# A change to a kernel

A Trainium2 kernel in raw Bass. Each change is traced through the code before it is run; then its result is given, and at the end why.

## The inputs

The reference program's inputs, by name, type and shape:

~~~text
L0_attn_x: float32 [4, 512, 128]
L0_attn_w_qkv: float32 [384, 128]
L0_attn_b_qkv: float32 [384]
L0_attn_w_out: float32 [128, 128]
L0_attn_b_out: float32 [128]
L0_ffn_Wg: float32 [128, 8]
L0_ffn_W1: float32 [8, 128, 256]
L0_ffn_b1: float32 [8, 256]
L0_ffn_W2: float32 [8, 256, 128]
L0_ffn_b2: float32 [8, 128]
L0_c: float32 [4, 128]
L0_wmod: float32 [128, 768]
L1_attn_Wq: float32 [128, 128]
L1_attn_Wk: float32 [128, 128]
L1_attn_Wv: float32 [128, 128]
L1_attn_Wo: float32 [128, 128]
L1_attn_bo: float32 [128]
L1_attn_betas: float32 [1, 4, 1, 1]
L1_attn_mem: float32 [4, 32, 32]
L1_attn_z: float32 [4, 32, 1]
L1_ffn_Wqkv: float32 [6, 128, 3072]
L1_ffn_q_scale: float32 [6, 64]
L1_ffn_k_scale: float32 [6, 64]
L1_ffn_Wo: float32 [6, 1024, 128]
L1_ffn_ln_g: float32 [6, 128]
L1_ffn_ln_b: float32 [6, 128]
L1_ffn_W1: float32 [6, 128, 682]
L1_ffn_b1: float32 [6, 682]
L1_ffn_W2: float32 [6, 341, 128]
L1_ffn_b2: float32 [6, 128]
L1_c: float32 [4, 128]
L1_wmod: float32 [128, 768]
~~~

## The kernel

This version passes the check below. Parts that the changes do not touch are left out, as marked.

~~~python
import math
from contextlib import ExitStack
import numpy as np
import concourse.bass as bass
from concourse import mybir
F32 = mybir.dt.float32
F32R = mybir.dt.float32r
BF16 = mybir.dt.bfloat16
ALU = mybir.AluOpType
ACT = mybir.ActivationFunctionType
AX = mybir.AxisListType
P = 128
B = 4
S = 512
T = S // P
EPS = 1e-5
BIG = -1e30
# ... lines 18 to 20 left out
DEPTH, HL, DL, WIN = 6, 16, 64, 32
INNER = HL * DL
PAIRS = HL // 2
DI = int(P * 4 * 2 / 3)
CH = [(0, P), (P, P), (2 * P, DI - 2 * P)]
FFC = len(CH)
GW = 32
G = P // GW
# ... lines 29 to 31 left out
def shape_constants():
# ... lines 33 to 36 left out
    alibi = np.where(d <= 0, d, BIG).astype(f)
    causal = np.where(d <= 0, 0.0, BIG).astype(f)
# ... lines 39 to 42 left out
    first = ok & ~((p[:, None] < WIN) & (j < WIN))
    wmask = np.stack([np.where(ok, 0.0, BIG), np.where(first, 0.0, BIG)], 1).astype(f)
    half = np.arange(0, DL, 2, dtype=f)
# ... lines 46 to 50 left out
    power = (t - S // 2) / f(WIN // 2)
# ... lines 52 to 63 left out
class Chain:
    def __init__(self, eng, sem, base=0):
        self.eng, self.sem, self.base, self.n = eng, sem, base, 0
# ... lines 67 to 69 left out
    def mark(self, ins):
        ins.then_inc(self.sem, 1)
        self.n += 1
    def settle(self):
        self.eng.wait_ge(self.sem, self.base + self.n)
DVE_A = 64
def build(nc, ins, out):
    ctx = ExitStack()
# ... lines 78 to 89 stand in the diff
        rot = sb("rot", [P, 4, T, DL])
        rev = sb("rev", [P, T, NE])
# ... lines 92 to 100 left out
        cw = sb("cw", [P, 3, 2, B])
        modT = sb("modT", [P, B, NMOD])
        gsgn = sb("gsgn", [P, B, NMOD])
        gneg = sb("gneg", [P, B, NMOD])
# ... lines 105 to 111 stand in the diff
        qks = sb("qks", [P, 2, DEPTH, DL])
        lcol = sb("lcol", [P, DEPTH, 9])
        lcur = sb("lcur", [P, 9])
        rtab = sb("rtab", [P, 4, T, DL])
# ... lines 116 to 128 stand in the diff
        Qm = nc.alloc_sbuf_tensor_at("Qm", [P, 2, S], F32R, offset=slab_at + 8 * G * S)
        ARENA = 27504
        arena = sb("arena", [P, ARENA])
        class Area:
            def __init__(self):
                self.at = 0
# ... lines 135 to 169 left out
        wmod = setup.take(2, 6 * P)
        rt = a.take(12, T * NE)
# ... lines 172 to 178 stand in the diff
        ss = a.take(2, 2 * HL).rearrange("p k (h u) -> p k h u", u=2)
        rr = a.take(2, HL)
        Vt = a.take(T, INNER)
        qT = a.take(PAIRS, P)
        kT = a.take(PAIRS, WIN + S)
# ... lines 184 to 191 left out
        fa = a.take(FFC, S)
        V2 = slab[:, 0:G * INNER].rearrange("p (b w f) -> p b w f", b=2, w=G)
        On = slab[:, G * INNER:(G + 1) * INNER]
        pj = ctx.enter_context(nc.psum_tensor("pj", [P, 2, S], F32))
        tr = ctx.enter_context(nc.psum_tensor("tr", [P, 2, S], F32))
        sc = ctx.enter_context(nc.psum_tensor("sc", [P, 2, S], F32))
        oo = ctx.enter_context(nc.psum_tensor("oo", [P, 2, S], F32))
# ... lines 199 to 204 left out
        ld_q, ld_k, ld_v, ld_wo, ld_ff = sem("ld_q"), sem("ld_k"), sem("ld_v"), sem("ld_wo"), sem("ld_ff")
        st_out = sem("st_out")
        dve_c, pool_c = sem("dve_c"), sem("pool_c")
        zeroed, passed = sem("zeroed"), sem("passed")
# ... lines 209 to 225 left out
        lg_mm, lg_sub, lg_exp, routed, s_tr, s_ev = (
            sem("lg_mm"), sem("lg_sub"), sem("lg_exp"), sem("routed"), sem("s_tr"), sem("s_ev"))
# ... lines 228 to 234 stand in the diff
            sem("qk_tr"), sem("qk_cp"), sem("sc_mm"), sem("t_sub"), sem("e_exp"), sem("ri_ok"))
        e_tr, on_ok, on_tr = sem("e_tr"), sem("on_ok"), sem("on_tr")
        v2_in = (sem("v2_even"), sem("v2_odd"))
        pt_cp, o_mm, o_cp, wo_mm, y_att, xs_f = (
            sem("pt_cp"), sem("o_mm"), sem("o_cp"), sem("wo_mm"), sem("y_att"), sem("xs_f"))
        w1_mm, gelu_ev, ff_ev, w2_mm, y_ff = (
            sem("w1_mm"), sem("gelu_ev"), sem("ff_ev"), sem("w2_mm"), sem("y_ff"))
        lnb_in, lnb_var, lnb_rstd, lnb_norm, lnb_back, lnb_out = (
            sem("lnb_in"), sem("lnb_var"), sem("lnb_rstd"), sem("lnb_norm"), sem("lnb_back"), sem("lnb_out"))
        wmask_ok = sem("wmask_ok")
        lc_ok = sem("lc_ok")
# ... lines 246 to 250 left out
        LNB = (lnb_in, lnb_var, lnb_rstd, lnb_norm, lnb_back, lnb_out, lnb_bn, lnb_ag)
        LNA_BANKS = [(tr[:, 0], tr[:, 1]) if i in (0, 7) else (sc[:, 1], oo[:, 1]) if i in (3, 4)
# ... lines 253 to 258 stand in the diff
                eng.wait_ge(s_, v_)
        def apart(eng):
            eng.sem_inc(passed, 1)
        block = ctx.enter_context(nc.Block())
        N_CONST = []
# ... lines 264 to 288 stand in the diff
                sp.dma_start(dst, src, allow_slow_non_contiguous=True).then_inc((ld_const, ld_late)[late], 16)
                N_CONST.append(late)
            load(ident[:, :], ins["ident"])
# ... lines 292 to 299 left out
            sp.wait_ge(zeroed, 1)
            for j in range(2):
                for c in range(3):
                    load(bst[c * GW:(c + 1) * GW, 0, j, :],
                         ins["L0_attn_b_qkv"][j * P:(j + 1) * P].rearrange("(g r) -> r g", g=G))
            load(bv[:, :], ins["L0_attn_b_qkv"][2 * P:3 * P].partition_broadcast(P))
# ... lines 306 to 312 stand in the diff
                sp.dma_start(xtok, x_v[bass.ds(b, 1)].rearrange("a p t k -> (a p) t k")).then_inc(ld_x, 16)
            load_x(0)
            load(wg[:, :], ins["L0_ffn_Wg"], 1)
            load(mw1, ins["L0_ffn_W1"].rearrange("e k h -> k e h"), 1)
            load(mw2, ins["L0_ffn_W2"].rearrange("e (c k) n -> k e c n", c=2), 1)
            for c in range(2):
                load(mb1[:, :, c], ins["L0_ffn_b1"][:, c * P:(c + 1) * P].rearrange("e k -> k e"), 1)
# ... lines 320 to 326 stand in the diff
                load(memz[h * D1:(h + 1) * D1, P + h:P + h + 1], ins["L1_attn_z"][h], 1)
            load(wmask[:, :, :], ins["wmask"], 1)
            load(rot[:, :, :, :], ins["rot"], 1)
# ... lines 330 to 333 left out
            for k, (o, n) in enumerate(CH):
                for part_ in range(2):
                    load(lcol[0:n, :, 3 + 3 * part_ + k],
                         ins["L1_ffn_b1"][:, part_ * DI + o:part_ * DI + o + n].rearrange("l k -> k l"), 1)
# ... lines 338 to 350 stand in the diff
                sp.dma_start(wo[:, :, :], w_v[bass.ds(l, 1)].rearrange("a k p n -> (a k) p n")
                             ).then_inc(ld_wo, 16)
            def ff_weights(l):
                wait(sp, w2_mm, l * B)
                apart(sp)
                sp.dma_start(w1[:, :], ins["L1_ffn_W1"][bass.ds(l, 1)].rearrange("a k n -> (a k) n")
                             ).then_inc(ld_ff, 16)
                for k, (o, n) in enumerate(CH):
                    sp.dma_start(w2[0:n, k, :],
                                 ins["L1_ffn_W2"][bass.ds(l, 1), o:o + n, :].rearrange("a k n -> (a k) n")
                                 ).then_inc(ld_ff, 16)
            def windows(g, t):
                sp.wait_ge(v_cp, g * 2 + 2)
                apart(sp)
                wait(sp, o_mm, g - 1)
                apart(sp)
                for u in range(2):
                    f = slice(u * S, (u + 1) * S)
                    for w in range(1, G):
                        sp.dma_start(V2[u * DL:(u + 1) * DL, t % 2, w, :],
                                     Vt[(w - 1) * WIN:(w + 1) * WIN, t, f]).then_inc(v2_in[t % 2], 16)
                    sp.dma_start(V2[u * DL + WIN:(u + 1) * DL, t % 2, 0, :], Vt[0:WIN, t, f]
                                 ).then_inc(v2_in[t % 2], 16)
                    if t > 0:
# ... lines 375 to 391 stand in the diff
            run_slots(sp, slot)
            out_v = out.rearrange("b (t p) k -> b p t k", p=P)
            with sp.Fori(0, B) as b:
                sp.wait_ge(f_cp, b + 1)
                sp.dma_start(out_v[bass.ds(b, 1)].rearrange("a p t k -> (a p) t k"), xn[:, :, :]
                             ).then_inc(st_out, 16)
            sp.wait_ge(st_out, 16 * B)
# ... lines 399 to 404 left out
        def _(pe):
            def mm(o, l, r, start=True, stop=True, **k):
                return nc.tensor.matmul(o, l, r, start=start, stop=stop, **k)
            def tp(o, i):
                return nc.tensor.transpose(o, i, ident[0:i.shape[0], 0:i.shape[0]])
            def norm_in(sems, bank, src):
                for t in range(T):
                    last = tp(bank[:, t * P:(t + 1) * P], src[:, t * P:(t + 1) * P])
                last.then_inc(sems[0], 1)
            def norm_back(sems, bank, k):
                pe.wait_ge(sems[3], k + 1)
                for t in range(T):
                    last = tp(bank[:, t * P:(t + 1) * P], xn[:, t, :])
                last.then_inc(sems[4], 1)
# ... lines 419 to 579 left out
            def project(g, t, c):
                if c < 2:
# ... lines 582 to 588 stand in the diff
                    pr = 4 * (j % 2) + u
                    last = tp(tr[:, j % 2, u * P:(u + 1) * P], ra[:, t % 2, j // 2, pr * P:(pr + 1) * P])
# ... lines 591 to 596 left out
            def turn_out(g, j):
                pe.wait_ge(on_ok, g + 1)
# ... lines 599 to 602 left out
            def window_scores(g, t, u):
                pe.wait_ge(qk_cp, g * 4 + 4)
                wait(pe, t_sub, g)
# ... lines 606 to 616 left out
            def values(n, g, t):
# ... lines 618 to 620 left out
                wait(pe, on_ok, g)
# ... lines 622 to 630 left out
            def ff_up(m, k):
                o, w = CH[k]
# ... lines 633 to 651 stand in the diff
                    for j in range(2):
                        if c_:
                            pe.wait_ge(qk_cp, g * 4 - 4 + j + 1)
                        else:
                            pe.wait_ge(o_cp, g * 2 - 6 + j + 1)
                        turn_probs(g - 2, j)
                def turn_q():
                    for j in range(2):
                        if isinstance(g, int) and g == 2:
                            pe.wait_ge(qk_cp, 2 + j + 1)
                        wait(pe, o_cp, g * 2 - 6 + j + 1)
                        turn(g - 1, t - 1, j)
                def turn_k():
                    for j in range(2):
                        if d_:
                            pe.wait_ge(pt_cp, g * 2 - 4 + j + 1)
                        else:
                            pe.wait_ge(qk_cp, g * 4 - 4 + j + 1)
                        turn(g - 1, t - 1, 2 + j)
                def out_():
                    for j in range(2):
                        if c_:
# ... lines 674 to 752 stand in the diff
            with pe.Fori(0, B) as b:
                pe.wait_ge(x_fin, b + 1)
# ... lines 755 to 759 left out
        def _(ve):
            v = nc.vector
            def ln_stats(sems, bank, k):
                ve.wait_ge(sems[0], k + 1)
                for t in range(T):
                    last = v.bn_stats(stats[:, t, :], bank[:, t * P:(t + 1) * P])
                last.then_inc(sems[6], 1)
                ve.wait_ge(sems[6], k + 1)
                apart(ve)
                for t in range(T):
                    last = v.bn_aggr(mv[:, t, :], stats[:, t, :])
                last.then_inc(sems[7], 1)
                ve.wait_ge(sems[7], k + 1)
                v.tensor_scalar(rstd[:, :], mv[:, :, 1], EPS, None, ALU.add).then_inc(sems[1], 1)
            def ln_apply(sems, bank, k):
                ve.wait_ge(sems[2], k + 1)
                for t in range(T):
                    last = v.tensor_scalar(xn[:, t, :], bank[:, t * P:(t + 1) * P], mv[:, t, 0:1],
                                           rstd[:, t:t + 1], ALU.subtract, ALU.mult)
                last.then_inc(sems[3], 1)
# ... lines 780 to 1012 left out
            def clamp(g, k):
                ve.wait_ge(ss_ok, g * 4 + 2 * k + 2)
                wait(ve, qk_rdy, g * 2 - 2 + k + 1)
                apart(ve)
                v.tensor_reduce(rr[:, k, :], ss[:, k, :, :], AX.X, ALU.max).then_inc(r_ok, 1)
            def soft1(g):
# ... lines 1019 to 1022 left out
                v.tensor_tensor(Tm.rearrange("p (a u) b -> p u a b", u=2),
                                sc[:, :, :].rearrange("p u (a b) -> p u a b", b=2 * WIN),
                                mx.rearrange("p (u a) -> p u a", u=2).unsqueeze(3)
                                .broadcast_to([P, 2, PAIRS, 2 * WIN]), ALU.subtract).then_inc(t_sub, 1)
            def soft2(g):
                ve.wait_ge(e_exp, g + 1)
                v.tensor_reduce(sm, Ex, AX.X, ALU.add).then_inc(sm_ok, 1)
                ve.wait_ge(sm_ok, g + 1)
                v.reciprocal(ri, sm).then_inc(ri_ok, 1)
            def weighted(g):
                ve.wait_ge(ri_ok, g + 1)
                wait(ve, on_tr, g * 2)
                ve.wait_ge(o_mm, g + 1)
                apart(ve)
                v.tensor_tensor(On.rearrange("p (a u d) -> p u a d", u=2, d=DL),
# ... lines 1038 to 1043 stand in the diff
                    v.tensor_tensor(rtab[:, 2 * k], rot[:, 2 * k], qv.broadcast_to([P, T, DL]), ALU.mult)
                    for u in range(2):
                        h_ = slice(u * DL // 2, (u + 1) * DL // 2)
                        o_ = slice((1 - u) * DL // 2, (2 - u) * DL // 2)
                        last = v.tensor_tensor(rtab[:, 2 * k + 1, :, h_], rot[:, 2 * k + 1, :, h_],
                                               qks[:, k, bass.ds(l, 1), o_].broadcast_to([P, T, DL // 2]),
                                               ALU.mult)
                last.then_inc(tabs, 1)
                ve.wait_ge(tabs, l + 1)
                apart(ve)
            def ff_gate(m, k):
                w = CH[k][1]
                ve.wait_ge(gelu_ev, m * FFC + k + 1)
# ... lines 1057 to 1115 stand in the diff
                ch = Chain(ve, dve_c, b * 2 + dve_setup + B // 2 * DVE_A)
                wait(ve, f_tr, b)
                ch.do(v.tensor_copy(mcur[:, 0:1, :], modT[:, bass.ds(b, 1), :]))
                ch.do(v.tensor_scalar(tmp[:, :], YT[:, bass.ds(b * S, S)], mcur[:, 0, 6 + GB:7 + GB], None,
                                      ALU.mult))
                v.tensor_tensor(xcur[:, 0, :], XT[:, bass.ds(b * S, S)], tmp[:, :], ALU.add).then_inc(x_fin, 1)
                ve.wait_ge(f_tr, b + 1)
                wait(ve, st_out, b * 16)
# ... lines 1124 to 1128 left out
        def _(ac):
            def act(o, i, f, **k):
                return nc.scalar.activation(o, i, f, **k)
# ... lines 1132 to 1134 left out
            def ln_finish(sems, bank, k, scale, bias, dst):
                ac.wait_ge(sems[4], k + 1)
                act(dst, bank, ACT.Identity, scale=scale, bias=bias).then_inc(sems[5], 1)
            def norm_end(p, i):
                c_, s_ = LN_COLS[i // 2]
# ... lines 1140 to 1148 left out
            def attention(p, k, u_):
# ... lines 1150 to 1193 left out
                act(oTs, tr[:, 0], ACT.Copy).then_inc(of_ev, 1)
# ... lines 1195 to 1208 left out
            with ac.Fori(0, B // 2) as p:
                ac.wait_ge(mod_cur, p + 1)
                norm_end(p, 0)
                for k in range(2):
                    attention(p, k, 0)
                    attention(p, k, 1)
                    if k == 0:
                        ac.wait_ge(ld_late, n_late)
                        experts(p, 0)
# ... lines 1218 to 1229 stand in the diff
            def copy_v(g, t, c):
                ac.wait_ge(pj_mm, g * 6 + c + 5)
                act(Vt[:, t, :].rearrange("p (u a d) -> p a u d", u=2, d=DL)[:, 4 * c:4 * c + 4],
                    pj[:, c].rearrange("p (a u d) -> p a u d", u=2, d=DL), ACT.Copy).then_inc(v_cp, 1)
            def take_qk_part(g, t, j):
# ... lines 1235 to 1238 left out
                act(dst, src, ACT.Copy).then_inc(qk_cp, 1)
            def take_probs(g, j):
                ac.wait_ge(e_tr, g * 2 + j + 1)
                if j == 0:
                    wait(ac, o_mm, g)
                act(PT[:, 4 * j:4 * j + 4, :], tr[:, j].rearrange("p (a b) -> p a b", b=P), ACT.Copy
                    ).then_inc(pt_cp, 1)
            def take_out(g, t, j):
                ac.wait_ge(on_tr, g * 2 + j + 1)
                act(oT[:, 4 * j:4 * j + 4, t * P:(t + 1) * P], tr[:, j].rearrange("p (a b) -> p a b", b=P),
                    ACT.Copy).then_inc(o_cp, 1)
            def gelu(m, k):
                w = CH[k][1]
# ... lines 1252 to 1263 stand in the diff
                    ac.wait_ge(t_sub, g)
                    wait(ac, e_tr, g * 2 - 2)
# ... lines 1266 to 1279 stand in the diff
                    square(g, 1)
# ... lines 1281 to 1328 stand in the diff
            p_ = nc.gpsimd
            ch = Chain(gp, pool_c)
            p_.memset(bst[:, :, :, :], 0.0).then_inc(zeroed, 1)
            p_.memset(memz[:, :], 0.0).then_inc(zeroed, 1)
            p_.memset(lcol[:, :, :], 0.0).then_inc(zeroed, 1)
            ch.do(p_.memset(half_neg[:, :], -0.5))
            gp.wait_ge(ld_const, n_const)
            def power(sems, k):
                gp.wait_ge(sems[1], k + 1)
                p_.tensor_tensor(rstd[:, :], rstd[:, :], half_neg[:, 0:T], ALU.pow).then_inc(sems[2], 1)
            def mask_heads(p, u_):
                b, hb, sbs, gb, ab, li = places(p, 0, u_)
                for h in range(H0):
# ... lines 1342 to 1344 left out
                    gp.wait_ge(st_lo, ab * 2 * G + 2 * g_ + 1)
                    if h >= 2:
                        gp.wait_ge(scores, (hb + h - 1) * T)
# ... lines 1348 to 1350 left out
            with gp.Fori(0, B // 2) as p:
                power(LNA, p * 8)
                mask_heads(p, 0)
                mask_heads(p, 1)
# ... lines 1355 to 1361 stand in the diff
                gp.wait_ge(rot_ev, g * 4 + 2 * k + 2)
                r_ = ra[:, t % 2, k, :]
                p_.tensor_tensor(r_, r_, rb[:, k, :], ALU.add).then_inc(sum_ok, 1)
                gp.wait_ge(r_ok, g * 2 + k + 1)
                p_.tensor_tensor(rr[:, k, :], rr[:, k, :], half_neg[:, 0:HL], ALU.pow).then_inc(pow_ok, 1)
                gp.wait_ge(sum_ok, g * 2 + k + 1)
                gp.wait_ge(pow_ok, g * 2 + k + 1)
# ... lines 1369 to 1382 stand in the diff
        'L1_attn_Wv', 'L1_attn_Wo', 'L1_attn_bo', 'L1_attn_betas', 'L1_attn_mem', 'L1_attn_z',
        'L1_ffn_Wqkv', 'L1_ffn_q_scale', 'L1_ffn_k_scale', 'L1_ffn_Wo', 'L1_ffn_ln_g', 'L1_ffn_ln_b',
# ... lines 1385 to 1398 left out
~~~

## The check

Each version is built for the chip and then run in the instruction-level simulator with its race detector on. The run must end, and the outputs must be finite and agree with the reference within bounds. A version can fail by a data race, a semaphore race, a deadlock, NaN or inf, wrong values, a read of memory that it has not written, or a refusal by the build. The simulator fills memory that was never written with NaN and refuses most reads of bytes that still belong to an earlier tile.

## Change 1, to the kernel above

~~~diff
--- before.py
+++ after.py
@@ -78,12 +78,15 @@
     with ctx:
         def sb(name, shape, dt=F32):
             return ctx.enter_context(nc.sbuf_tensor(name, shape, dt))
+        def here():
+            return (nc.sbuf_base + 31) // 32 * 32
         def sem(name):
             return ctx.enter_context(nc.semaphore(name))
         ident = sb("ident", [P, P])
         identb = sb("identb", [P, P], BF16)
-        alibi = sb("alibi", [P, S])
-        causal = sb("causal", [P, S])
+        biases_at = here()
+        biases = sb("biases", [P, 2, S])
+        alibi, causal = biases[:, 0, :], biases[:, 1, :]
         hm = sb("hm", [P, GW // D0])
         wmask = sb("wmask", [P, 2, 2 * WIN])
         wmaskb = sb("wmaskb", [P, 2, 2 * WIN], BF16)
@@ -105,7 +108,11 @@
         mcur = sb("mcur", [P, 2, NMOD])
         memz = sb("memz", [P, P + H1])
         beta = sb("beta", [P, 3, H1])
-        wqkv = sb("wqkv", [P, 3 * INNER])
+        wqkv_at = here()
+        wqkv = sb("wqkv", [P, 3, INNER])
+        w_lo = nc.alloc_sbuf_tensor_at("w_lo", [P, 3, INNER], F32R, offset=wqkv_at)
+        w_hi = (sb("wq_hi", [P, INNER], F32R), sb("wk_hi", [P, INNER], F32R),
+                nc.alloc_sbuf_tensor_at("wv_hi", [P, INNER], F32R, offset=biases_at))
         wo = sb("wo", [P, PAIRS, P])
         w1 = sb("w1", [P, 2 * DI])
         w2 = sb("w2", [P, FFC, P])
@@ -116,13 +123,17 @@
         XT = sb("XT", [P, B * S])
         YT = sb("YT", [P, B * S])
         xcur = sb("xcur", [P, 2, S])
+        hT_at = here()
         hT = sb("hT", [P, 2, S])
+        xs_lo = nc.alloc_sbuf_tensor_at("xs_lo", [P, S], F32R, offset=hT_at + 4 * S)
         xn = sb("xn", [P, T, P])
         stats = sb("stats", [P, T, 6])
         mv = sb("mv", [P, T, 2])
         rstd = sb("rstd", [P, T])
+        tmp_at = here()
         tmp = sb("tmp", [P, S])
-        slab_at = nc.sbuf_base
+        xs_hi = nc.alloc_sbuf_tensor_at("xs_hi", [P, S], F32R, offset=tmp_at)
+        slab_at = here()
         slab = sb("slab", [P, (2 * G + 2) * S])
         Qst = nc.alloc_sbuf_tensor_at("Qst", [P, G, S], F32R, offset=slab_at)
         Kst = nc.alloc_sbuf_tensor_at("Kst", [P, G, S], F32R, offset=slab_at + 4 * G * S)
@@ -172,7 +183,7 @@
         rs4 = a.take(6, T)
         sT = a.take(S)
         a = Area()
-        xsA, xsF, hB = tmp, xcur[:, 0, :], hT[:, 0, :]
+        xsF, hB = xcur[:, 0, :], hT[:, 0, :]
         ra = a.take(2, 2 * INNER).rearrange("p r (k n) -> p r k n", k=2)
         rb = a.take(2, INNER)
         sq = a.take(2, S)
@@ -228,7 +239,8 @@
         m_h, m_relu, m_bc, m_sc, m_y = (
             sem("m_h"), sem("m_relu"), sem("m_bc"), sem("m_sc"), sem("m_y"))
         y_in = sem("y_in")
-        xs_a, tabs = sem("xs_a"), sem("tabs")
+        xs_h, xs_m, xs_l, tabs = sem("xs_h"), sem("xs_m"), sem("xs_l"), sem("tabs")
+        wh_ok, wl_ok = (sem("wq_h"), sem("wk_h"), sem("wv_h")), (sem("wq_l"), sem("wk_l"), sem("wv_l"))
         pj_mm, sq_ev, rot_ev, ss_ok, qk_rdy, v_cp = (
             sem("pj_mm"), sem("sq_ev"), sem("rot_ev"), sem("ss_ok"), sem("qk_rdy"), sem("v_cp"))
         qk_tr, qk_cp, sc_mm, t_sub, e_exp, ri_ok = (
@@ -253,6 +265,7 @@
                      else (oo[:, 0], oo[:, 1]) for i in range(8)]
         LN_COLS = ((CA, SA), (CB, SB), (6 + CA, 6 + SA), (6 + CB, 6 + SB))
         FFB = (sc, tr, oo)
+        LD_W = (ld_q, ld_k, ld_v)
         LNB_BANKS = (oo[:, 0], oo[:, 1])
         def wait(eng, s_, v_):
             if not (isinstance(v_, int) and v_ <= 0):
@@ -264,25 +277,34 @@
         NB = DEPTH * B
         NTILE = NB * T
         class Slot:
-            def __init__(self, n, t, l, b, m, lm=None, ym=None, new=True, c_=True, d_=True):
-                self.args = (n, t, new, c_, d_, m, lm)
-                self.l, self.b, self.ym = l, b, ym
-                self.starts = new and t == 0 and isinstance(b, int)
-                self.later = new and isinstance(b, int) and not isinstance(l, int)
+            def __init__(self, l, b, t):
+                self.l, self.b, self.t = l, b, t
+                self.n = l * B + b
+                self.g = self.n * T + t
+                first, last = isinstance(l, int) and l == 0, isinstance(l, int) and l == DEPTH
+                self.later = not isinstance(l, int)
+                self.new = not last
+                self.c_ = t < 1 and b == 0 if last else not (first and b == 0 and t < 1)
+                self.d_ = t < 2 and b == 0 if last else not (first and b == 0 and t < 2)
+                self.m1 = None if (first and b < 1) or (last and b > 0) else self.n - 1
+                self.m2 = None if first and b < 2 else self.n - 2
+                self.l1 = l if b >= 1 else l - 1
+                self.l2 = l if b >= 2 else l - 1
+                self.y0, self.y1, self.y2 = ((b - k) % B * S for k in range(3))
+                self.ahead = None if last or (b == B - 1 and isinstance(l, int) and l == DEPTH - 1) else (b + 1) % B * S
         def run_slots(eng, slot):
+            tiles = [(b, t) for b in range(B) for t in range(T)]
+            for b, t in tiles[:-1]:
+                slot(Slot(0, b, t))
+            with eng.Fori(1, DEPTH) as l:
+                slot(Slot(l - 1, *tiles[-1]))
+                for b, t in tiles[:-1]:
+                    slot(Slot(l, b, t))
+            slot(Slot(DEPTH - 1, *tiles[-1]))
             for t in range(T):
-                slot(Slot(0, t, 0, 0, m=None, c_=t >= 1, d_=t >= 2))
-            with eng.Fori(1, B) as b:
-                for t in range(T):
-                    slot(Slot(b, t, 0, b, m=b - 1, lm=0, ym=b - 1))
-            with eng.Fori(1, DEPTH) as l:
-                for t in range(T):
-                    slot(Slot(l * B, t, l, 0, m=l * B - 1, lm=l - 1, ym=B - 1))
-                with eng.Fori(1, B) as b:
-                    for t in range(T):
-                        slot(Slot(l * B + b, t, l, b, m=l * B + b - 1, lm=l, ym=b - 1))
-            for t in range(T):
-                slot(Slot(NB, t, DEPTH, 0, m=NB - 1, lm=DEPTH - 1, ym=B - 1, new=False, c_=t < 1, d_=t < 2))
+                slot(Slot(DEPTH, 0, t))
+            for t in range(2):
+                slot(Slot(DEPTH, 1, t))
         @block.sync
         def _(sp):
             def load(dst, src, late=0):
@@ -306,7 +328,7 @@
             load(bout[:, 0:1], ins["L0_attn_b_out"].unsqueeze(1))
             load(bout[:, 1:2], ins["L1_attn_bo"].unsqueeze(1))
             load(hm[:, :], ins["hm"])
-            load(alibi[:, :], ins["alibi"])
+            load(alibi, ins["alibi"])
             x_v = ins["L0_attn_x"].rearrange("b (t p) k -> b p t k", p=P)
             def load_x(b):
                 sp.wait_ge(x_tr, b + 1)
@@ -320,7 +342,7 @@
             load(mb2[:, :], ins["L0_ffn_b2"], 1)
             load(rev[:, :, :], ins["rev"], 1)
             load_x(1)
-            load(causal[:, :], ins["causal"], 1)
+            load(causal, ins["causal"], 1)
             sp.wait_ge(zeroed, 3)
             for h in range(H1):
                 load(memz[h * D1:(h + 1) * D1, h * D1:(h + 1) * D1], ins["L1_attn_mem"][h], 1)
@@ -338,13 +360,12 @@
             with sp.Fori(2, B) as b:
                 load_x(b)
             w_v = ins["L1_ffn_Wo"].rearrange("l (p k) n -> l k p n", k=P)
-            def qkv_weights(l):
-                for k, s_ in enumerate((ld_q, ld_k, ld_v)):
-                    wait(sp, pj_mm, l * (6 * T * B) - 4 + 2 * k if not (isinstance(l, int) and l == 0) else 0)
-                    apart(sp)
-                    sp.dma_start(wqkv[:, k * INNER:(k + 1) * INNER],
-                                 ins["L1_ffn_Wqkv"][bass.ds(l, 1), :, k * INNER:(k + 1) * INNER]
-                                 .rearrange("a k n -> (a k) n")).then_inc(s_, 16)
+            def qkv_weights(l, k):
+                wait(sp, pj_mm, (l * (T * B) - 1) * 6 + 2 + 2 * k)
+                apart(sp)
+                sp.dma_start(wqkv[:, k, :],
+                             ins["L1_ffn_Wqkv"][bass.ds(l, 1), :, k * INNER:(k + 1) * INNER]
+                             .rearrange("a k n -> (a k) n")).then_inc(LD_W[k], 16)
             def wo_weights(l):
                 wait(sp, wo_mm, l * (2 * B))
                 apart(sp)
@@ -375,17 +396,21 @@
                         sp.dma_start(V2[u * DL:u * DL + WIN, t % 2, 0, :], Vt[P - WIN:P, t - 1, f]
                                      ).then_inc(v2_in[t % 2], 16)
             def slot(s_):
-                n, t, new, c_, d_, m, lm = s_.args
-                g = n * T + t
-                if s_.later and t == 0:
-                    qkv_weights(s_.l)
-                if c_:
+                l, b, t, g = s_.l, s_.b, s_.t, s_.g
+                if s_.later and b == 0 and t == 0:
+                    qkv_weights(l, 2)
+                if s_.c_:
                     windows(g - 1, (t - 1) % T)
-                if s_.later and t == 2:
-                    wo_weights(s_.l)
-                if s_.later and t == 3:
-                    ff_weights(s_.l)
-            qkv_weights(0)
+                if s_.later and b == 0 and t == 2:
+                    wo_weights(l)
+                if s_.later and b == 1 and t == 1:
+                    ff_weights(l)
+                if s_.ahead is not None and b == B - 1 and t == T - 1:
+                    qkv_weights(l + 1, 0)
+                    qkv_weights(l + 1, 1)
+            for k in range(3):
+                sp.dma_start(wqkv[:, k, :], ins["L1_ffn_Wqkv"][0, :, k * INNER:(k + 1) * INNER]
+                             ).then_inc(LD_W[k], 16)
             wo_weights(0)
             ff_weights(0)
             sp.wait_ge(zeroed, 7)
@@ -582,7 +607,11 @@
                     wait(pe, v_cp, g * 2 - 1 + c)
                 else:
                     pe.wait_ge(rot_ev, g * 4 + c - 1)
-                mm(pj[:, c % 2], xsA[:, t * P:(t + 1) * P], wqkv[:, c * S:(c + 1) * S]).then_inc(pj_mm, 1)
+                x_, w_ = slice(t * P, (t + 1) * P), slice(c % 2 * S, (c % 2 + 1) * S)
+                k = c // 2
+                mm(pj[:, c % 2], xs_hi[:, x_], w_hi[k][:, w_], stop=False)
+                mm(pj[:, c % 2], xs_hi[:, x_], w_lo[:, k, w_], start=False, stop=False)
+                mm(pj[:, c % 2], xs_lo[:, x_], w_hi[k][:, w_], start=False).then_inc(pj_mm, 1)
             def turn(g, t, j):
                 pe.wait_ge(qk_rdy, g * 2 + j // 2 + 1)
                 for u in range(4):
@@ -633,19 +662,19 @@
                 mm(FFB[k][0:w, 0], w1[:, DI + o:DI + o + w], hB)
                 mm(FFB[k][0:w, 1], w1[:, o:o + w], hB).then_inc(w1_mm, 1)
             def slot(s_):
-                n, t, new, c_, d_, m, lm = s_.args
-                g = n * T + t
+                l, b, t, n, g = s_.l, s_.b, s_.t, s_.n, s_.g
+                new, c_, d_, m1, m2 = s_.new, s_.c_, s_.d_, s_.m1, s_.m2
                 n2, t2 = (n, t - 2) if t >= 2 else (n - 1, t + 2)
-                ff = m is not None
+                tiles = g - 2 if new or b == 0 and t < 3 else NTILE
                 def values_():
-                    if ff and t == 0:
-                        pe.wait_ge(y_ff, m + 1)
-                    if ff and t == 1:
-                        pe.wait_ge(y_att, m * 2 + 1)
-                    if ff and t == 2:
-                        pe.wait_ge(y_att, m * 2 + 2)
-                    if ff and t == 3:
-                        pe.wait_ge(lnb_out, m + 1)
+                    if t == 0 and m1 is not None:
+                        pe.wait_ge(y_att, m1 * 2 + 1)
+                    if t == 1 and m2 is not None:
+                        pe.wait_ge(y_ff, m2 + 2)
+                    if t == 2 and m1 is not None:
+                        pe.wait_ge(y_att, m1 * 2 + 2)
+                    if t == 3 and m1 is not None:
+                        pe.wait_ge(lnb_out, m1 + 1)
                     values(n2, g - 2, t2)
                 def turn_probs_():
                     pe.wait_ge(e_exp, g - 1)
@@ -674,79 +703,82 @@
                             pe.wait_ge(qk_cp, g * 4 - 4 + 2 + j + 1)
                         else:
                             pe.wait_ge(pt_cp, g * 2 - 4 + j + 1)
-                        if ff and t == 3:
-                            pe.wait_ge(ff_ev, m * FFC + 2)
+                        if t == 0 and m2 is not None:
+                            pe.wait_ge(ff_ev, m2 * FFC + 2)
                         turn_out(g - 2, j)
-                def wo_half(i):
+                def wo_half(m, i):
                     pe.wait_ge(o_cp, (m * T + 2 + 2 * i) * 2)
-                    pe.wait_ge(on_ok, g - 2)
-                    if i == 0:
-                        pe.wait_ge(ld_wo, lm * 16 + 16)
                     half = slice(i * (S // 2), (i + 1) * (S // 2))
                     for p_ in range(PAIRS):
                         last = mm(oo[:, 0, half], wo[:, p_, :], oT[:, p_, half], start=(p_ == 0),
                                   stop=(p_ == PAIRS - 1))
                     last.then_inc(wo_mm, 1)
                 if new:
-                    if s_.starts:
-                        pe.wait_ge(ld_q, s_.l * 16 + 16)
+                    if b == 0 and t == 0:
+                        pe.wait_ge(wl_ok[0], l + 1)
                     if t < 2:
-                        pe.wait_ge(xs_a, n * 2 + t + 1)
+                        pe.wait_ge(xs_l, n * 2 + t + 1)
                     project(g, t, 0)
                     project(g, t, 1)
                 if c_:
                     turn_q()
-                if ff and 1 <= t <= 2:
-                    wo_half(t - 1)
-                if ff and t == 3:
-                    norm_back(LNB, LNB_BANKS[1], m)
+                if t == 0 and m2 is not None:
+                    pe.wait_ge(t_sub, g - 1 if c_ else NTILE)
+                    if b == 2:
+                        pe.wait_ge(ld_ff, s_.l2 * 64 + 64)
+                    ff_up(m2, 0)
+                if t == 1 and m2 is not None:
+                    for k, (o, w) in enumerate(CH):
+                        pe.wait_ge(ff_ev, m2 * FFC + 3)
+                        last = mm(oo[:, 0], w2[0:w, k, :], fa[0:w, k, :], start=(k == 0), stop=(k == FFC - 1))
+                    last.then_inc(w2_mm, 1)
+                if t == 2 and m1 is not None:
+                    pe.wait_ge(on_ok, g - 2)
+                    wo_half(m1, 1)
                 if new:
-                    if s_.starts:
-                        pe.wait_ge(ld_k, s_.l * 16 + 16)
+                    if b == 0 and t == 0:
+                        pe.wait_ge(wl_ok[1], l + 1)
                     project(g, t, 2)
                 if d_:
                     turn_probs_()
-                if ff and t == 3:
-                    pe.wait_ge(lnb_out, m + 1)
-                    pe.wait_ge(t_sub, g - 1 if new else NTILE)
-                    pe.wait_ge(ld_ff, lm * 64 + 64)
-                    ff_up(m, 0)
+                if t == 3 and m1 is not None:
+                    norm_back(LNB, LNB_BANKS[1], m1)
                 if c_:
                     turn_k()
+                if new:
+                    project(g, t, 3)
                 if d_:
                     values_()
-                if new:
-                    project(g, t, 3)
+                if t == 0 and m2 is not None:
+                    if c_:
+                        pe.wait_ge(qk_cp, g * 4)
+                    ff_up(m2, 1)
                 if c_:
-                    if ff and t == 3:
-                        pe.wait_ge(ff_ev, m * FFC + 1)
+                    if t == 0 and m2 is not None:
+                        pe.wait_ge(ff_ev, m2 * FFC + 1)
                     window_scores(g - 1, (t - 1) % T, 0)
                 if new:
-                    if s_.starts:
-                        pe.wait_ge(ld_v, s_.l * 16 + 16)
+                    if b == 0 and t == 0:
+                        pe.wait_ge(wl_ok[2], l + 1)
                     project(g, t, 4)
-                if ff and t == 3:
-                    pe.wait_ge(qk_cp, g * 4 if new else NTILE * 4)
-                    pe.wait_ge(o_cp, g * 2 - 4 if new else NTILE * 2)
-                    ff_up(m, 1)
                 if c_:
                     window_scores(g - 1, (t - 1) % T, 1)
+                if t == 0 and m2 is not None:
+                    pe.wait_ge(on_ok, g - 1 if d_ else NTILE)
+                    ff_up(m2, 2)
+                if d_:
+                    out_()
+                if t == 2 and m1 is not None:
+                    pe.wait_ge(xs_f, m1 + 1)
+                    pe.wait_ge(on_ok, g - 1 if d_ else NTILE)
+                    norm_in(LNB, LNB_BANKS[0], xsF)
                 if new:
                     project(g, t, 5)
-                if ff and t == 3:
-                    pe.wait_ge(on_ok, g - 1 if d_ else NTILE)
-                    ff_up(m, 2)
-                if d_:
-                    out_()
-                if ff and t == 2:
-                    pe.wait_ge(xs_f, m + 1)
-                    pe.wait_ge(on_ok, g - 1 if d_ else NTILE)
-                    norm_in(LNB, LNB_BANKS[0], xsF)
-                if ff and t == 3:
-                    for k, (o, w) in enumerate(CH):
-                        pe.wait_ge(ff_ev, m * FFC + 3)
-                        last = mm(oo[:, 0], w2[0:w, k, :], fa[0:w, k, :], start=(k == 0), stop=(k == FFC - 1))
-                    last.then_inc(w2_mm, 1)
+                if new and t == 3:
+                    if b == 0:
+                        pe.wait_ge(ld_wo, l * 16 + 16)
+                    pe.wait_ge(on_ok, g - 1)
+                    wo_half(n, 0)
             pe.wait_ge(wmask_ok, 1)
             run_slots(pe, slot)
             pe.wait_ge(y_ff, NB + 1)
@@ -1038,6 +1070,9 @@
                                 oo[:, :, :].rearrange("p u (a d) -> p u a d", d=DL),
                                 ri.rearrange("p (a u) -> p u a", u=2).unsqueeze(3)
                                 .broadcast_to([P, 2, PAIRS, DL]), ALU.mult).then_inc(on_ok, 1)
+            def weights_low(l, k):
+                ve.wait_ge(wh_ok[k], l + 1)
+                v.tensor_tensor(w_lo[:, k, :], wqkv[:, k, :], w_hi[k][:, :], ALU.subtract).then_inc(wl_ok[k], 1)
             def tables(l):
                 for k in range(2):
                     qv = qks[:, k, bass.ds(l, 1), :]
@@ -1057,59 +1092,64 @@
                 v.scalar_tensor_tensor(out=fa[0:w, k, :], in0=FFB[k][0:w, 1], scalar=lcur[0:w, 3 + k:4 + k],
                                        in1=ge[0:w, k, :], op0=ALU.add, op1=ALU.mult).then_inc(ff_ev, 1)
             def slot(s_):
-                n, t, new, c_, d_, m, lm = s_.args
-                g = n * T + t
-                ff = m is not None
-                y = YT[:, bass.ds(s_.ym * S, S)] if ff else None
+                l, b, t, n, g = s_.l, s_.b, s_.t, s_.n, s_.g
+                new, c_, d_, m1, m2 = s_.new, s_.c_, s_.d_, s_.m1, s_.m2
                 def add_attention(i):
-                    half = YT[:, bass.ds(s_.ym * S + i * (S // 2), S // 2)]
-                    ve.wait_ge(wo_mm, m * 2 + i + 1)
+                    half = YT[:, s_.y1 + i * (S // 2):s_.y1 + (i + 1) * (S // 2)]
+                    ve.wait_ge(wo_mm, m1 * 2 + i + 1)
                     apart(ve)
                     v.tensor_tensor(half, oo[:, 0, i * (S // 2):(i + 1) * (S // 2)], half, ALU.add
                                     ).then_inc(y_att, 1)
-                if s_.starts:
-                    tables(s_.l)
-                if ff and t == 3:
-                    ln_apply(LNB, LNB_BANKS[0], m)
+                if new and b == 0 and t == 0:
+                    tables(l)
                 if new:
                     wait(ve, qk_tr, g * 4 - 8 + 2)
                     rotate(g, t, 0)
                     lengths(g, 0)
-                if d_:
-                    soft2(g - 2)
+                if t == 3 and m1 is not None:
+                    ln_apply(LNB, LNB_BANKS[0], m1)
                 if new:
                     rotate(g, t, 1)
                     lengths(g, 1)
                     clamp(g, 0)
-                if ff and 1 <= t <= 2:
-                    add_attention(t - 1)
-                if ff and t == 3:
-                    ve.wait_ge(lc_ok, m + 1)
-                    ff_gate(m, 0)
+                if t == 0 and m1 is not None:
+                    add_attention(0)
+                if t == 1 and m2 is not None:
+                    y = YT[:, s_.y2:s_.y2 + S]
+                    ve.wait_ge(w2_mm, m2 + 1)
+                    apart(ve)
+                    v.scalar_tensor_tensor(out=y, in0=oo[:, 0], scalar=lcur[:, 2:3], in1=y,
+                                           op0=ALU.add, op1=ALU.add).then_inc(y_ff, 1)
+                if t == 2 and m1 is not None:
+                    add_attention(1)
+                if d_:
+                    soft2(g - 2)
+                if t == 0 and m2 is not None:
+                    ff_gate(m2, 0)
                 if new:
                     wait(ve, qk_tr, g * 4 - 8 + 4)
                     rotate(g, t, 2)
                     lengths(g, 2)
+                if d_:
+                    weighted(g - 2)
+                if new:
                     rotate(g, t, 3)
                     lengths(g, 3)
                     clamp(g, 1)
-                if d_:
-                    weighted(g - 2)
-                if ff and t == 3:
-                    ff_gate(m, 1)
+                if t == 0 and m2 is not None:
+                    ff_gate(m2, 1)
                 if c_:
                     soft1(g - 1)
-                if ff and t == 2:
-                    ln_stats(LNB, LNB_BANKS[0], m)
-                if ff and t == 3:
-                    ff_gate(m, 2)
-                    ve.wait_ge(w2_mm, m + 1)
-                    apart(ve)
-                    v.scalar_tensor_tensor(out=y, in0=oo[:, 0], scalar=lcur[:, 2:3], in1=y,
-                                           op0=ALU.add, op1=ALU.add).then_inc(y_ff, 1)
+                if t == 0 and m2 is not None:
+                    ff_gate(m2, 2)
+                if t == 2 and m1 is not None:
+                    ln_stats(LNB, LNB_BANKS[0], m1)
+                if s_.ahead is not None and b == B - 1 and t == T - 1:
+                    weights_low(l + 1, 1)
             v.tensor_copy(wmaskb[:, :, :], wmask[:, :, :]).then_inc(wmask_ok, 1)
             ve.sem_inc(y_ff, 1)
-            ve.wait_ge(zeroed, 8)
+            ve.wait_ge(zeroed, 9)
+            weights_low(0, 1)
             run_slots(ve, slot)
             ve.wait_ge(y_ff, NB + 1)
             def finish(b):
@@ -1218,12 +1258,16 @@
                         experts(p, 1)
                 norm_end(p, 7)
             hp = P // 2
-            ac.wait_ge(zeroed, 8)
+            ac.wait_ge(zeroed, 9)
             ac.wait_ge(y_in, B + 1)
             def shifted(dst, y, lo, hi):
                 act(dst[0:hp, lo:hi], y[0:hp, lo:hi], ACT.Copy)
                 a_ = max(lo, 1)
                 return act(dst[hp:P, a_:hi], y[hp:P, a_ - 1:hi - 1], ACT.Copy)
+            def weights_high(l, k):
+                ac.wait_ge(LD_W[k], l * 16 + 16)
+                apart(ac)
+                act(w_hi[k][:, :], wqkv[:, k, :], ACT.Copy).then_inc(wh_ok[k], 1)
             def square(g, c):
                 ac.wait_ge(pj_mm, g * 6 + c + 1)
                 act(sq[:, c % 2], pj[:, c % 2], ACT.Square).then_inc(sq_ev, 1)
@@ -1252,12 +1296,14 @@
                 ac.wait_ge(w1_mm, m * FFC + k + 1)
                 act(ge[0:w, k, :], FFB[k][0:w, 0], ACT.Gelu, bias=lcur[0:w, 6 + k:7 + k]).then_inc(gelu_ev, 1)
             def slot(s_):
-                n, t, new, c_, d_, m, lm = s_.args
-                g, g2, t2 = n * T + t, n * T + t - 2, (t - 2) % T
-                ff = m is not None
+                l, b, t, n, g = s_.l, s_.b, s_.t, s_.n, s_.g
+                new, c_, d_, m1, m2 = s_.new, s_.c_, s_.d_, s_.m1, s_.m2
+                g2, t2 = g - 2, (t - 2) % T
                 def out_():
                     if t == 2:
-                        wait(ac, wo_mm, n * 2)
+                        wait(ac, wo_mm, n * 2 - 1)
+                    if t == 0:
+                        wait(ac, wo_mm, n * 2 - 2)
                     for j in range(2):
                         take_out(g2, t2, j)
                 def exp_():
@@ -1266,14 +1312,7 @@
                     wait(ac, sm_ok, g - 1)
                     apart(ac)
                     act(Ex, Tm, ACT.Exp, scale=8.0).then_inc(e_exp, 1)
-                y0 = YT[:, bass.ds(s_.b * S, S)] if new and t == 0 else None
                 if new:
-                    if t == 0:
-                        if not (isinstance(s_.l, int) and s_.l == 0):
-                            ac.wait_ge(y_ff, n - B + 2)
-                        wait(ac, pj_mm, n * (6 * T) - 18)
-                        apart(ac)
-                        shifted(xsA, y0, 0, P).then_inc(xs_a, 1)
                     wait(ac, ss_ok, g * 4 - 1)
                     square(g, 0)
                     wait(ac, ss_ok, g * 4)
@@ -1281,48 +1320,62 @@
                 if c_:
                     take_qk_part(g - 1, (t - 1) % T, 0)
                     take_qk_part(g - 1, (t - 1) % T, 1)
-                if ff and t == 3:
-                    ac.wait_ge(lc_ok, m + 1)
-                    ln_finish(LNB, LNB_BANKS[1], m, lcur[:, 0:1], lcur[:, 1:2], hB)
+                if new and t == 0:
+                    wait(ac, pj_mm, n * (6 * T))
+                    apart(ac)
+                    shifted(xs_hi, YT[:, s_.y0:s_.y0 + S], P, S).then_inc(xs_h, 1)
+                if t == 0 and m2 is not None:
+                    gelu(m2, 0)
                 if new:
-                    if t == 0:
-                        wait(ac, pj_mm, n * (6 * T))
-                        apart(ac)
-                        shifted(xsA, y0, P, S).then_inc(xs_a, 1)
                     ac.wait_ge(ss_ok, g * 4 + 1)
                     square(g, 2)
                 if d_:
                     take_probs(g2, 0)
                     take_probs(g2, 1)
-                if ff and t == 3:
-                    gelu(m, 0)
+                if t == 3 and m1 is not None:
+                    ac.wait_ge(lc_ok, m1 + 1)
+                    ln_finish(LNB, LNB_BANKS[1], m1, lcur[:, 0:1], lcur[:, 1:2], hB)
                 if c_:
                     take_qk_part(g - 1, (t - 1) % T, 2)
                     take_qk_part(g - 1, (t - 1) % T, 3)
                 if new:
                     ac.wait_ge(ss_ok, g * 4 + 2)
                     square(g, 3)
-                if ff and t == 2:
-                    y = YT[:, bass.ds(s_.ym * S, S)]
-                    ac.wait_ge(y_att, m * 2 + 2)
+                if t == 0 and m2 is not None:
+                    gelu(m2, 1)
+                if t == 2 and m1 is not None:
+                    ac.wait_ge(y_att, m1 * 2 + 2)
                     apart(ac)
-                    shifted(xsF, y, 0, S).then_inc(xs_f, 1)
-                    ac.wait_ge(y_ff, m + 1)
+                    shifted(xsF, YT[:, s_.y1:s_.y1 + S], 0, S).then_inc(xs_f, 1)
+                    wait(ac, y_ff, n)
                     apart(ac)
-                    act(lcur[:, :].unsqueeze(1), lcol[:, bass.ds(lm, 1), :], ACT.Copy).then_inc(lc_ok, 1)
+                    act(lcur[:, :].unsqueeze(1), lcol[:, bass.ds(s_.l1, 1), :], ACT.Copy).then_inc(lc_ok, 1)
+                if s_.ahead is not None and t == 3:
+                    if b == B - 1:
+                        weights_high(l + 1, 0)
+                    if not (isinstance(l, int) and l == 0 and b < B - 1):
+                        ac.wait_ge(y_ff, n + 1 - B + 2)
+                    ac.wait_ge(pj_mm, n * (6 * T) + 6)
+                    apart(ac)
+                    shifted(xs_hi, YT[:, s_.ahead:s_.ahead + S], 0, P).then_inc(xs_h, 1)
                 if new:
                     wait(ac, o_mm, g - T + 2)
+                    if b == 0 and t == 0:
+                        weights_high(l, 2)
                     copy_v(g, t, 0)
-                if ff and t == 3:
-                    gelu(m, 1)
+                if t == 0 and m2 is not None:
+                    gelu(m2, 2)
+                if s_.ahead is not None and b == B - 1 and t == 3:
+                    weights_high(l + 1, 1)
+                if d_:
+                    out_()
                 if new:
                     copy_v(g, t, 1)
-                if ff and t == 3:
-                    gelu(m, 2)
-                if d_:
-                    out_()
                 if c_:
                     exp_()
+            weights_high(0, 0)
+            shifted(xs_hi, YT[:, 0:S], 0, P).then_inc(xs_h, 1)
+            weights_high(0, 1)
             run_slots(ac, slot)
         @block.gpsimd
         def _(gp):
@@ -1355,7 +1408,7 @@
                 for i in range(3, 8):
                     power(LNA, p * 8 + i)
             gp.wait_ge(y_in, B + 1)
-            for area in (kT[:, :, 0:WIN], V2, xsA[:, 0:1], xsF[:, 0:1]):
+            for area in (kT[:, :, 0:WIN], V2, xs_hi[:, 0:1].bitcast(F32), xs_lo[:, 0:1].bitcast(F32), xsF[:, 0:1]):
                 p_.memset(area, 0.0).then_inc(zeroed, 1)
             p_.memset(ss[:, :, :, 1], 1e-24).then_inc(zeroed, 1)
             def normed(g, t, k):
@@ -1369,14 +1422,42 @@
                 r3 = r_.rearrange("p (h d) -> p h d", d=DL)
                 p_.tensor_tensor(r3, r3, rr[:, k, :].unsqueeze(2).broadcast_to([P, HL, DL]), ALU.mult
                                  ).then_inc(qk_rdy, 1)
+            def low_half(k, y, lo, hi):
+                gp.wait_ge(xs_h, k)
+                apart(gp)
+                hp = P // 2
+                p_.tensor_tensor(xs_lo[0:hp, lo:hi], y[0:hp, lo:hi], xs_hi[0:hp, lo:hi], ALU.subtract
+                                 ).then_inc(xs_m, 1)
+                gp.wait_ge(xs_m, k)
+                a_ = max(lo, 1)
+                p_.tensor_tensor(xs_lo[hp:P, a_:hi], y[hp:P, a_ - 1:hi - 1], xs_hi[hp:P, a_:hi], ALU.subtract
+                                 ).then_inc(xs_l, 1)
+                gp.wait_ge(xs_l, k)
+                apart(gp)
+            def weights_low(l, k):
+                gp.wait_ge(wh_ok[k], l + 1)
+                p_.tensor_tensor(w_lo[:, k, :], wqkv[:, k, :], w_hi[k][:, :], ALU.subtract).then_inc(wl_ok[k], 1)
             def slot(s_):
-                n, t, new, c_, d_, m, lm = s_.args
-                g = n * T + t
-                if m is not None and t == 3:
-                    power(LNB, m)
-                if new:
+                l, b, t, n, g = s_.l, s_.b, s_.t, s_.n, s_.g
+                if t == 3 and s_.m1 is not None:
+                    power(LNB, s_.m1)
+                if s_.new:
+                    if t == 0:
+                        wait(gp, qk_rdy, g * 2)
+                        low_half(n * 2 + 2, YT[:, s_.y0:s_.y0 + S], P, S)
                     normed(g, t, 0)
+                    if b == 0 and t == 0:
+                        weights_low(l, 2)
+                    if s_.ahead is not None and t == 3:
+                        gp.wait_ge(qk_rdy, g * 2 + 1)
+                        if b == B - 1:
+                            weights_low(l + 1, 0)
+                            gp.wait_ge(wl_ok[0], l + 2)
+                        low_half(n * 2 + 3, YT[:, s_.ahead:s_.ahead + S], 0, P)
                     normed(g, t, 1)
+            weights_low(0, 0)
+            gp.wait_ge(wl_ok[0], 1)
+            low_half(1, YT[:, 0:S], 0, P)
             run_slots(gp, slot)
 _INS = ['L0_attn_x', 'L0_attn_w_qkv', 'L0_attn_b_qkv', 'L0_attn_w_out', 'L0_attn_b_out', 'L0_ffn_Wg',
         'L0_ffn_W1', 'L0_ffn_b1', 'L0_ffn_W2', 'L0_ffn_b2', 'L0_c', 'L0_wmod', 'L1_attn_Wq', 'L1_attn_Wk',
~~~

### Trace

1. Hunks in order.
 - Memory: `alibi`/`causal` become halves of `biases`. `w_lo` lies on `wqkv`, `wv_hi` on `biases`, `xs_lo` on `hT[:,1]`, `xs_hi` on `tmp`. `wq_hi` and `wk_hi` are new, 4096 bytes each per partition.
 - Semaphores: `xs_a` goes; `xs_h`, `xs_m`, `xs_l`, `wh_ok`, `wl_ok` come, and `LD_W` names the old `ld_q`, `ld_k`, `ld_v`.
 - `Slot`/`run_slots`: one slot per tile, with `m1=n-1` and `m2=n-2`; the tail is `Slot(6,0,0..3)` and `Slot(6,1,0..1)`.
 - SP: weight loads are split per k and moved.
 - PE: three F32R products per projection; feed-forward moves to t=0 and t=1 with m2; norm_in/norm_back stay at t=2/3 with m1; `wo_half(n,0)` moves to t=3.
 - DVE: `weights_low(.,1)`, reordered adds and gates.
 - ACT: `weights_high`, `shifted` to `xs_hi`, gelu at t=0.
 - Pool: an extra memset (zeroed 9), `low_half`, `weights_low` for k=0 and 2.

2. Aliases. `biases` holds 2·512·4 = 4096 bytes and `wv_hi` needs 1024·4 = 4096: equal. ACT first writes `wv_hi` after `ac.wait_ge(y_in, B + 1)`, past the first layer's loops. `tmp` is next written as such in `finish`, after `ve.wait_ge(y_ff, NB + 1)`. `hB` is `hT[:,0]`, disjoint from `xs_lo` at +4·S bytes. The growth is 8 KiB; many tensors are left out, so no total can be formed.

3. Are all weight bytes reloaded only after use? `qkv_weights(l,k)` waits `(l*16-1)*6+2+2k`. For l=1, k=0 that is 92: tile 15's two q projections (90+2). For k=2 it is 96, all of tile 15. ACT rounds into `w_hi[k]` after `LD_W[k] >= l*16+16`; the low part is then written in place after `wh_ok[k]`, and PE waits `wl_ok[k] >= l+1`. Closed for all three k.

4. Input halves. `xs_h` counts: 1 before the slots, 2n+2 at t=0, 2n+3 at t=3. Pool's `low_half` takes 1, 2n+2, 2n+3, and PE waits `xs_l >= n*2+t+1`, so 2n+1 at t=0 and 2n+2 at t=1. Columns 0:P are overwritten after `pj_mm >= n*24+6`, so tile 0 of the batch has been projected; P:S after `n*24`. Column 0 of partitions 64–127 comes from the memsets, seen through `zeroed >= 9`. Closed.

5. Is YT current when copied ahead? For n=3 ACT waits `y_ff >= n+1-B+2 = 2`. One unit comes from `ve.sem_inc(y_ff, 1)` and one from m=0, which is added at slot n=2, t=1. Closed; l=0, b<3 needs no earlier layer.

6. Could ACT at slot b=3, t=3 hang on `weights_high(l+1,1)`? It needs the K load, which needs `pj_mm = 6g+4`, that is `project(g,3)`. Before that PE needs turns, `norm_back` and `rot_ev` 4g+2; ACT's squares 0–2, takes and `ln_finish` all stand earlier in its slot, and DVE's `ln_apply` precedes `rotate(g,1)`. SP's `windows(g-1)` needs only earlier V copies and values. No cycle. At b=0, t=0 the V load needs only the previous tile's `pj_mm`. No cycle there either.

7. oo bank use in ordinary slots. `wo_half(n,0)` at t=3 waits `on_ok >= g-1`, its sum is added at the next t=0, and `values_` there waits `y_att >= m1*2+1`. At t=2 `wo_half(m1,1)` waits `on_ok >= g-2`, and `values_` waits `y_att >= m1*2+2`. At t=1 the w2 products wait `ff_ev >= m2*3+3`; `values_` waits `y_ff >= m2+2`. These agree.

8. DVE lost its `lc_ok` wait. `ff_gate` waits `gelu_ev`, and ACT runs gelu only after its own `ac.wait_ge(lc_ok, m1 + 1)` in the t=3 slot before. Closed. `lcur` is rewritten after `wait(ac, y_ff, n)`, which is m=n-2's last use: closed.

9. The removed PE wait `pe.wait_ge(lnb_out, m + 1)` stood before `ff_up(m, 0)`, under the same condition. `lnb_out` is the increment of `ln_finish`, by which ACT writes `hB` and finishes reading `LNB_BANKS[1] = oo[:, 1]`. What now orders `ff_up`, which reads `hB` in `mm(FFB[k][0:w, 0], w1[:, DI + o:DI + o + w], hB)`? The only wait on `lnb_out` left is `if t == 3 and m1 is not None: pe.wait_ge(lnb_out, m1 + 1)` inside `values_`, called under `if d_:`.
 - Middle trip n=5: slot (1,1,3) has d_ true, PE waits `lnb_out >= 5` (m1=4), and slot n=6, t=0 runs `ff_up(4,0)`. Ordered.
 - Tail: `Slot(6,0,3)` has n=24, g=99. `d_ = t < 2 and b == 0` is False, c_ is False, new is False, m1=23. PE runs only `norm_back(LNB, LNB_BANKS[1], 23)`, which increments `lnb_back` to 24. `values_` is skipped, so there is no wait for `lnb_out` 24.

10. Next PE slot, `Slot(6,1,0)`: n=25, m2=23, c_ and d_ False. Its waits are `t_sub >= NTILE` (96), already met by soft1 of tile 95 in slot (6,0,0), whose increment PE need not await further; `ld_ff` is asked only for b=2. Then `ff_up(23,0)` reads `hB`. ACT meanwhile wakes on `lnb_back >= 24` and writes `hB` in `ln_finish(23)`. Could something else order them? `ff_up` is shown whole and waits on nothing; `norm_back` waits only for `lnb_norm`, which precedes ACT's write. Nothing orders the read of `hB` with the write.

11. The same gap continues. `ff_up(23,1)` has its `qk_cp` wait under `if c_`, and the `ff_ev` wait stands under c_ as well. `ff_up(23,2)` waits only `on_ok >= NTILE`, already met, and writes `oo[:, 1]` while ACT may still read that bank in `ln_finish`. The Trainium skill's PSUM page says a TensorE write against a ScalarE read of one bank and quadrant is a collision that the hardware neither arbitrates nor stalls. So there are two unordered pairs, on SBUF and on PSUM.

12. Other tail places. `norm_in` at slot (6,0,2) waits `xs_f >= 24`, which follows `y_att`, so oo bank 0 is free. Slot (6,1,1) waits `ff_ev` 72. Both hold.

13. Weighing. The weight split, the ahead copies and the slot counts close. The fault of steps 9–11 is on every schedule: PE signals `lnb_back` and goes straight to reading what ACT only then begins to write. Values of batch 23 would also be wrong, but the race detector sees the unordered accesses first. What stays unseen is whether the builder accepts the F32R operands. The forecast is a data race on `hB` (and oo bank 1) in the drain slots.

Verdict before the run: it fails with a data race (chance of passing: 4 in 100).

### Result

The version failed with a data race.

~~~text
PsumBankConflict: PSUM bank conflict (core 0): Activation READ(oo) and the earlier PE WRITE(oo) both use PSUM bank 7, partitions 0-31, and nothing orders them: the earlier instruction is PE instruction #20201 and engine Activation is only synchronized with PE instructions through #20195.
Prior Instruction I-11463 :  PE Matmult out=[dt.float32@oo_set+512:[[1024, 85], [1, 512]]] in=[dt.float32@hT_set:[[1024, 128], [1, 512]], dt.float32@w1_set+256:[[682, 128], [1, 85]]] start_tensor_calc=True stop_tensor_calc=True tile_size=(128, 128) tile_position=(0, 0)  update:S[w1_mm]++1
Current Instruction I-19742 : ACT Activation wait:S[lnb_back]>=24 out=[dt.float32@hT_set:[[1024, 128], [1, 512]]] in=[dt.float32@oo_set+512:[[1024, 128], [1, 512]], dt.float32@lcur_set+1:[[9, 128], [1, 1]], dt.float32@lcur_set:[[9, 128], [1, 1]], 0] func=ActivationFunctionType.Identity  update:S[lnb_out]++1
~~~

## Trying a fix

Steps 9 to 11 found this. PE #20201 is the second product of `ff_up(23, 2)` (85 rows, `w1` at 256) in `oo[:, 1]`; I-19742 is `ln_finish` on `lnb_back` 24. A repair must make PE await `lnb_out` 24 before `ff_up(23, 0)`, even without `values_`.

~~~diff
--- before.py
+++ after.py
@@ -724,4 +724,5 @@
                     turn_q()
                 if t == 0 and m2 is not None:
+                    pe.wait_ge(lnb_out, m2 + 1)
                     pe.wait_ge(t_sub, g - 1 if c_ else NTILE)
                     if b == 2:
~~~

The wait asks for 24 in the last feed-forward and orders both `hB` and `oo[:, 1]` behind `ln_finish`. It needs only `norm_back` of the preceding slot, so it closes no cycle; the next increment follows a later `norm_back`. `tr` is free through `o_cp` 192, `sc` through `t_sub` 96, bank 0 through `lnb_norm`. The run had already reached the drain. What remains is a hidden fault in the last slots or in the values. Chance of passing: 88 in 100.

The patched version passed the check.

The pass confirms that the added wait removes the reported conflict and shows no second fault in the simulator; the patched version was not run on a chip. It cures the fault. In ordinary slots `values_` has already met the wait, so it gives up only the unsafe overlap in the drain. The forecast's "It needs only `norm_back`" is too narrow: `ln_finish` also stands behind ACT's earlier waits, `lc_ok` among them.

## Why change 1 failed

The deciding rule is that engines have their own instruction streams and are ordered only through semaphores, as the Trainium skill's architecture page says. Before the change `pe.wait_ge(lnb_out, m + 1)` stood ahead of `ff_up(m, 0)` under the same `if ff and t == 3`, in the drain too. A chip can be harmed: `hB` can be read before it is written, and by the skill's PSUM page the bank overlap is an error.

The trace in hindsight. Steps 9 to 11 decided it and hold: step 9 found the lost order, step 10 the `hB` read, and step 11 the PSUM pair that the check reported. Step 13 expected the race on `hB` first, and the check stopped on the bank; the message does not report the `hB` pair, but the same wait orders it. Step 13 also says that the values of batch 23 would be wrong; the missing order only makes that possible, and no run shows it. The pass of the patched version settles in the simulator the points closed in steps 2 to 8; the F32R operands left open in step 13 had already been accepted when the failed version was built.

To carry over. When a wait beside its user is dropped and only a wait inside a conditional helper is left, trace every slot where that helper is skipped, the drain included. Check there that each later user of the buffer and PSUM bank still has an order.
